# A change to a kernel

A Trainium2 kernel in raw Bass for eight cores. Each change is traced through the code before it is run; then its result is given, and at the end why.

## The inputs

The reference program's inputs, by name, type and shape, before any split over the cores:

~~~text
x: float32 [1, 16, 2048, 2048]
L0_conv_w: float32 [1, 16, 16]
L0_conv_qw1: float32 [1, 2048, 1, 2, 16]
L0_conv_qw2: float32 [1, 2048, 1, 2, 16]
L0_conv_kw1: float32 [1, 2048, 1, 2, 16]
L0_conv_kw2: float32 [1, 2048, 1, 2, 16]
L0_conv_qdd: float32 [1, 2048, 1, 16]
L0_conv_kdd: float32 [1, 2048, 1, 16]
L1_conv_qw1: float32 [1, 2048, 1, 2, 16]
L1_conv_qw2: float32 [1, 2048, 1, 2, 16]
L1_conv_kw1: float32 [1, 2048, 1, 2, 16]
L1_conv_kw2: float32 [1, 2048, 1, 2, 16]
L1_conv_qdd: float32 [1, 2048, 1, 16]
L1_conv_kdd: float32 [1, 2048, 1, 16]
L1_conv_w: float32 [1, 16, 16]
~~~

## The kernel

This version passes the check below.

~~~python
import itertools
from contextlib import ExitStack
import concourse.bass as bass
from concourse import mybir
ALU = mybir.AluOpType
ACT = mybir.ActivationFunctionType
AX = mybir.AxisListType
F32 = mybir.dt.float32
P = 128
LAYERS = 2
RANK = 2
CORES = 8
TB = 128
SB = 2
MATS = TB
BATCHES = TB // MATS
PIECES = 1
SIDE = 128
PAIRS = SIDE // SB
GROUP = 8
GROUPS = SIDE // GROUP
GROUP_PAIRS = GROUP // SB
STEP = 32
STEP_GROUPS = STEP // GROUP
STEP_PAIRS = STEP // SB
ROUNDS = SIDE // STEP
SLOTS = 3
RINGS = 2
K_SLOTS = 8
FIRSTS = RANK + 1
DEPTHS = {"dve": 3, "pool": 3}
WARMUPS = 20
PARTS = 2
EXTRA = 8
AHEAD = 5
LENT = 57
PHASES = (("k", 0), ("q", 0), ("q", 1), ("k", 1))
def build(nc, x, base, q_factors, k_factors, out):
    STRIPS, HALVES = x.shape[:2]
    M = base.shape[2]
    FACTORS = FIRSTS + RANK * M
    E = P // M
    BLOCKS = STRIPS // PAIRS
    PIECE = SIDE // E
    PIECE_PAIRS = PIECE // SB
    TILES = [(h, bl) for h in range(HALVES) for bl in range(BLOCKS)]
    STEPS = [(tile, p, r) for tile in range(len(TILES)) for p in range(len(PHASES)) for r in range(ROUNDS)]
    K_STEPS = [step for step, (_, p, _) in enumerate(STEPS) if PHASES[p][0] == "k"]
    assert x.shape[2] == 1 and TB == SIDE and STEP == 2 * PIECE
    early, late = range(PIECE), range(PIECE, STEP)
    items = {
        "dve": [("piece", (layer, bl)) for layer, bl in ((0, 0), (1, 0), (0, 1), (1, 1))],
        "pool": [("rows", (h, layer, r, those)) for h in range(HALVES) for layer in range(LAYERS)
                 for r in range(ROUNDS) for those in (early, late)],
    }
    SENT_STEPS = 2
    X_AT = (0, PAIRS + EXTRA)
    Y_AT = (PAIRS, EXTRA)
    AHEAD_CHUNKS = EXTRA // GROUP_PAIRS
    def falling(tile, p):
        return PHASES[p][0] == "k" and (tile + (p > 0)) % 2 == 1 and (tile, p) != (len(TILES) - 1, len(PHASES) - 1)
    def chunk(tile, p, b):
        return GROUPS - 1 - b if falling(tile, p) else b
    def in_order(step, slots):
        if falling(*STEPS[step][:2]):
            return range(STEP_GROUPS - slots.stop, STEP_GROUPS - slots.start)
        return slots
    def chunks_of(step):
        if step == 0:
            return [("dve", range(slot, slot + 1)) for slot in range(STEP_GROUPS)]
        tile, p, _ = STEPS[step - 1]
        if p % 2 == 0:
            return [("dve", in_order(step, slots)) for slots in (range(0, 2), range(2, 4))]
        chunks = [("act", range(0, 2)), ("pool", range(2, 3)), ("dve", range(3, 4))]
        if tile < BLOCKS:
            chunks = [("act", range(0, 3)), ("dve", range(3, 4))]
        return [(b, in_order(step, slots)) for b, slots in chunks]
    with ExitStack() as ctx:
        def sb(name, shape):
            return ctx.enter_context(nc.sbuf_tensor(name, shape, F32))
        def sem(name):
            return ctx.enter_context(nc.semaphore(name))
        region = sb("tile", [P, 2 * PAIRS + EXTRA, SIDE, SB])
        ring = sb("ring", [P, RINGS, STEP, M, E])
        q_table = sb("q_table", [P, LAYERS, ROUNDS, STEP, M])
        k_table = sb("k_table", [P, K_SLOTS, STEP, M])
        same_e = sb("same_e", [P, E])
        same_m = sb("same_m", [P, M])
        same_m_of_piece = sb("same_m_of_piece", [P, M])
        base_sb = sb("base_sb", [P, LAYERS, M])
        pool_factors = sb("pool_factors", [P, DEPTHS["pool"], PIECE, FACTORS])
        pool_diag = sb("pool_diag", [P, PIECE, M])
        def lend(first, *sizes):
            room = region[:, first:, :, :].rearrange("p a t w -> p (a t w)")
            ends = list(itertools.accumulate(sizes))
            return [room[:, end - size:end] for size, end in zip(sizes, ends)]
        columns = nc.dram_tensor("columns", [LAYERS, BLOCKS, E, M, PIECE * M], F32).ap()
        prod = ctx.enter_context(nc.psum_tensor("prod", [P, SLOTS, GROUP, P], F32))
        mask = ctx.enter_context(nc.psum_tensor("mask", [P, E], F32))
        idle = ctx.enter_context(nc.psum_tensor("idle", [P, PIECE * M], F32))
        to_all, first_factors, ident, warm = lend(PAIRS + LENT, E * P, PIECE * FACTORS, P, 1)
        *late_factors, dve_diag, pieces = lend(2 * PAIRS, *[PIECE * FACTORS] * 2, PIECE * M, 2 * PIECE * M)
        diags = {"dve": dve_diag.rearrange("p (r n) -> p r n", n=M), "pool": pool_diag}
        pieces = pieces.rearrange("p (i r n) -> p i r n", i=2, n=M)
        factors = {"dve": [f.rearrange("p (r f) -> p r f", f=FACTORS) for f in (first_factors, *late_factors)],
                   "pool": [pool_factors[:, i, :, :] for i in range(DEPTHS["pool"])]}
        def factors_of(b, i):
            return 1 if b == "dve" and i == DEPTHS[b] else i % DEPTHS[b]
        third = prod[:, SLOTS - 1, :, :].rearrange("p j t -> p (j t)")
        half_table, bank = PIECE * M, GROUP * P // 2
        sent_to = [idle[:, :half_table], third[:, :half_table],
                   third[:, bank:bank + half_table], third[:, bank + half_table:bank + 2 * half_table]]
        base_loaded = sem("base_loaded")
        x_loaded = [sem(f"x_loaded{c}") for c in range(GROUPS)]
        stored = [sem(f"stored{c}") for c in range(GROUPS)]
        factors_loaded = {b: [sem(f"{b}_factors_loaded{i}") for i in range(DEPTHS[b])] for b in items}
        ident_zero = sem("ident_zero")
        ident_ready = sem("ident_ready")
        masks_ready = sem("masks_ready")
        base_ready = sem("base_ready")
        warmed = sem("warmed")
        to_all_ready = sem("to_all_ready")
        sent = sem("sent")
        sent_copied = sem("sent_copied")
        multiplied_out = {b: sem(f"{b}_multiplied_out") for b in items}
        summed = {b: sem(f"{b}_summed") for b in items}
        built = {b: sem(f"{b}_built") for b in items}
        saved = [sem(f"saved{i}") for i in range(LAYERS * BLOCKS)]
        k_loaded = [sem(f"k_loaded{i}") for i in range(K_SLOTS)]
        filled = {b: [sem(f"{b}_filled{i}") for i in range(RINGS)] for b in ("dve", "act", "pool")}
        multiplied = sem("multiplied")
        act_evac = sem("act_evac")
        dve_evac = sem("dve_evac")
        part_multiplied = sem("part_multiplied")
        part_added = sem("part_added")
        def group(tile, p, b):
            return (tile * len(PHASES) + p) * GROUPS + b
        def evacuated(tile, p, b):
            return (act_evac, dve_evac)[p % 2], (tile * 2 + p // 2) * GROUPS + b + 1
        def filled_by(step, slot):
            b = next(b for b, slots in chunks_of(step) if slot in slots)
            before = sum(o == b for s in range(step % RINGS, step, RINGS) for o, _ in chunks_of(s))
            those = [slots for o, slots in chunks_of(step) if o == b]
            return filled[b][step % RINGS], before + next(i for i, slots in enumerate(those) if slot in slots) + 1
        def wait_spread(eng, step):
            for _, slots in chunks_of(step):
                eng.wait_ge(*filled_by(step, slots[0]))
        def built_by(b, kind, what):
            return built[b], items[b].index((kind, what)) + 1
        def k_slot(step):
            return K_STEPS.index(step) % K_SLOTS
        def k_loads(step):
            return K_STEPS.index(step) // K_SLOTS + (k_slot(step) >= SENT_STEPS)
        def table_of(step):
            tile, p, r = STEPS[step]
            kind, layer = PHASES[p]
            return k_table[:, k_slot(step), :, :] if kind == "k" else q_table[:, layer, r, :, :]
        def factor_dmas(b, i):
            return E if items[b][i][0] == "piece" else 1
        def factors_there(b, i):
            those = [o for o in range(i + 1) if factors_of(b, o) == factors_of(b, i)]
            return factors_loaded[b][factors_of(b, i)], sum(factor_dmas(b, o) for o in those) * 16
        def make(eng, b, i):
            kind, what = items[b][i]
            count = PIECE
            sums = i * (2 if kind == "rows" else 1)
            diag, factor = diags[b][:, :, :], factors[b][factors_of(b, i)]
            first = factor[:, :, :RANK].rearrange("p r (f o) -> p r f o", o=1).broadcast_to([P, count, RANK, M])
            of_diag = factor[:, :, RANK:FIRSTS].broadcast_to([P, count, M])
            second = factor[:, :, FIRSTS:].rearrange("p r (f n) -> p r f n", f=RANK)
            same = same_m_of_piece if kind == "piece" else same_m
            if kind == "piece":
                entries = pieces[:, i % 2, :, :]
            else:
                h, layer, r, those = what
                entries = q_table[:, layer, r, those.start:those.stop, :]
            eng.wait_ge(*factors_there(b, i))
            if i:
                eng.wait_ge(built[b], i)
            eng.tensor_tensor(diag, same[:, :].rearrange("p (o n) -> p o n", o=1).broadcast_to([P, count, M]),
                              of_diag, ALU.mult).then_inc(multiplied_out[b], 1)
            eng.tensor_tensor(second, second, first, ALU.mult).then_inc(multiplied_out[b], 1)
            if kind == "piece" and i >= 2:
                eng.wait_ge(saved[i - 2], 16)
                eng.wait_ge(sent, SENT_STEPS * 2)
            if kind == "rows":
                eng.wait_ge(base_ready, 1)
                eng.wait_ge(multiplied_out[b], i * 2 + 1)
                eng.tensor_tensor(diag, diag, base_sb[:, layer, :].rearrange("p (o n) -> p o n", o=1).broadcast_to(
                    [P, count, M]), ALU.add).then_inc(summed[b], 1)
                sums += 1
                if h:
                    wait_spread(eng, STEPS.index((h * BLOCKS - 1, PHASES.index(("q", layer)), r)))
            eng.wait_ge(multiplied_out[b], i * 2 + 2)
            eng.tensor_tensor(entries, second[:, :, 0, :], second[:, :, 1, :], ALU.add).then_inc(summed[b], 1)
            eng.wait_ge(summed[b], sums + 1)
            eng.tensor_tensor(entries, entries, diag, ALU.add).then_inc(built[b], 1)
        def ready_to_spread(eng, step, slots):
            tile, p, r = STEPS[step]
            if step >= RINGS:
                before = STEPS[step - RINGS]
                last = in_order(step - RINGS, slots)[-1]
                eng.wait_ge(multiplied, group(*before[:2], before[2] * STEP_GROUPS + last) + 1)
            if step == 0:
                eng.wait_ge(sent, slots[-1] * GROUP // PIECE + 1)
            elif step < SENT_STEPS:
                eng.wait_ge(sent_copied, step)
            elif PHASES[p][0] == "k":
                eng.wait_ge(k_loaded[k_slot(step)], k_loads(step) * 32)
            else:
                those = early if slots[-1] * GROUP < late.start else late
                eng.wait_ge(*built_by("pool", "rows", (TILES[tile][0], PHASES[p][1], r, those)))
        def matrices(slots):
            return slice(slots.start * GROUP, slots.stop * GROUP)
        def spread_e(step, slots, e):
            return ring[:, step % RINGS, matrices(slots), :, e], table_of(step)[:, matrices(slots), :]
        def spread_all(step, slots, of_e):
            shape, those = [P, len(slots) * GROUP, M, E], matrices(slots)
            table = table_of(step)[:, those, :]
            if step == 0:
                half = those.start // PIECE
                table = sent_to[half].rearrange("p (r n) -> p r n", n=M)[:, those.start - half * PIECE:
                                                                        those.stop - half * PIECE, :]
            return (ring[:, step % RINGS, those, :, :],
                    table.rearrange("p j (n o) -> p j n o", o=1).broadcast_to(shape),
                    of_e[:, :].rearrange("p (a b e) -> p a b e", a=1, b=1).broadcast_to(shape), ALU.mult)
        def tile_of(tile, p, b):
            kind, layer = PHASES[p]
            first = (Y_AT, X_AT)[layer][tile % 2]
            if kind == "k":
                first += chunk(tile, p, b) * GROUP_PAIRS
                return region[:, first:first + GROUP_PAIRS, :, :]
            return region[:, first:first + PAIRS, b * GROUP:(b + 1) * GROUP, :]
        def products(tile, p, b):
            v = prod[:, group(tile, p, b) % SLOTS, :, :]
            if PHASES[p][0] == "k":
                return v.rearrange("p (a w) t -> p a t w", w=SB)
            return v.rearrange("p t (a w) -> p a t w", w=SB)
        part_pairs = GROUP_PAIRS // PARTS
        def in_parts(tile, p, b):
            return group(tile, p, b) >= group(len(TILES), 0, 0) - SLOTS
        def parts_of(b):
            first = (b - (GROUPS - SLOTS)) * PARTS + 1
            return [(first + i, slice(i * part_pairs, (i + 1) * part_pairs)) for i in range(PARTS)]
        block = ctx.enter_context(nc.Block())
        def load_factors(eng, b, i, shares=range(E)):
            kind, what = items[b][i]
            before = [o for o in range(i) if factors_of(b, o) == factors_of(b, i)]
            if before:
                eng.wait_ge(built[b], before[-1] + 1)
            there, loaded = factors[b][factors_of(b, i)], factors_loaded[b][factors_of(b, i)]
            if kind == "rows":
                h, layer, r, those = what
                first = r * STEP + those.start
                eng.dma_start(there.rearrange("p r f -> p (r f)"),
                              q_factors[layer, h, 0][:, first * FACTORS:(first + PIECE) * FACTORS]
                              ).then_inc(loaded, 16)
            else:
                layer, bl = what
                for share in shares:
                    first = bl * PAIRS + share * PIECE_PAIRS
                    some = k_factors[layer, first:first + PIECE_PAIRS, 0, :, :].rearrange("a (m e) f -> e m a f", e=E)
                    eng.dma_start(there[share * M:(share + 1) * M, :, :].rearrange("p (a w) f -> p a (w f)", w=SB),
                                  some[0]).then_inc(loaded, 16)
        @block.sync
        def _(sp):
            def strips(of, tile, those):
                h, bl = TILES[tile]
                first = bl * PAIRS
                return of[first + those.start:first + those.stop, h, 0, :, :, :].rearrange("a p t w -> p a t w")
            def load_x(tile, b):
                c = chunk(tile, 0, b)
                those = slice(c * GROUP_PAIRS, (c + 1) * GROUP_PAIRS)
                first = X_AT[tile % 2] + those.start
                sp.dma_start(region[:, first:first + GROUP_PAIRS, :, :], strips(x, tile, those)
                             ).then_inc(x_loaded[b], 16)
            def store(tile, b):
                first = chunk(tile, 3, b) * GROUP_PAIRS
                if not in_parts(tile, 3, b):
                    sp.wait_ge(*evacuated(tile, 3, b))
                    sp.dma_start(strips(out, tile, slice(first, first + GROUP_PAIRS)), tile_of(tile, 3, b)
                                 ).then_inc(stored[b], 16)
                    return
                for n, part in parts_of(b):
                    sp.wait_ge(part_added, n)
                    sp.dma_start(strips(out, tile, slice(first + part.start, first + part.stop)),
                                 tile_of(tile, 3, b)[:, part, :, :]).then_inc(stored[b], 16)
            def save(n):
                layer, bl = items["dve"][n][1]
                sp.wait_ge(built["dve"], n + 1)
                sp.dma_start(columns[layer, bl].rearrange("e m f -> (e m) f"),
                             pieces[:, n % 2, :, :].rearrange("p r n -> p (r n)")).then_inc(saved[n], 16)
            def load_columns(i):
                step = K_STEPS[i]
                tile, p, r = STEPS[step]
                what = PHASES[p][1], TILES[tile][1]
                if i >= K_SLOTS:
                    wait_spread(sp, K_STEPS[i - K_SLOTS])
                sp.wait_ge(saved[items["dve"].index(("piece", what))], 16)
                for half in range(STEP // PIECE):
                    some = columns[what[0], what[1], (ROUNDS - 1 - r if falling(tile, p) else r) * (STEP // PIECE) + half]
                    sp.dma_start(k_table[:, i % K_SLOTS, half * PIECE:(half + 1) * PIECE, :].rearrange("p r n -> p (r n)"),
                                 some.rearrange("m (o f) -> m o f", o=1).broadcast_to([M, E, PIECE * M])
                                 ).then_inc(k_loaded[i % K_SLOTS], 16)
            def load_first_x(c):
                if c >= AHEAD:
                    sp.wait_ge(x_loaded[c - AHEAD], 16)
                load_x(0, c)
            load_factors(sp, "dve", 0, range(E // 2))
            for c in range(3):
                load_first_x(c)
            load_factors(sp, "pool", 0)
            sp.dma_start(base_sb[:, :, :], base.rearrange("l p n -> p l n")).then_inc(base_loaded, 16)
            save(0)
            load_first_x(3)
            load_first_x(4)
            load_columns(2)
            load_first_x(5)
            load_columns(3)
            load_factors(sp, "pool", 1)
            for c in range(6, GROUPS):
                load_first_x(c)
                if c in (9, 12):
                    load_factors(sp, "pool", c // 3 - 1)
            for i in range(4, 7):
                load_factors(sp, "pool", i)
            load_factors(sp, "dve", 1)
            load_factors(sp, "dve", 2)
            for i in range(7, 2 * LAYERS * ROUNDS):
                load_factors(sp, "pool", i)
            save(1)
            for i in range(K_SLOTS // 2, K_SLOTS):
                load_columns(i)
            load_factors(sp, "dve", 3)
            save(2)
            save(3)
            for step, (tile, p, r) in enumerate(STEPS):
                if p in (1, 2):
                    i = (2 * tile + p) * ROUNDS + r
                    if K_SLOTS <= i < len(K_STEPS):
                        load_columns(i)
                if p in (1, 2) and tile % BLOCKS == BLOCKS - 1 and tile + 1 < len(TILES):
                    for half in range(2):
                        load_factors(sp, "pool", ((TILES[tile + 1][0] * LAYERS + p - 1) * ROUNDS + r) * 2 + half)
                if p == 2 and r == ROUNDS - 1 and tile + 1 < len(TILES):
                    for b in range(AHEAD_CHUNKS):
                        if tile:
                            sp.wait_ge(stored[GROUPS - 1 - b], tile * 16)
                        load_x(tile + 1, b)
                if p == 3:
                    for b in range(r * STEP_GROUPS, (r + 1) * STEP_GROUPS):
                        if tile + 1 < len(TILES) and b + AHEAD_CHUNKS < GROUPS:
                            sp.wait_ge(multiplied, group(tile, p, b) + 1)
                            load_x(tile + 1, b + AHEAD_CHUNKS)
                        store(tile, b)
            for c in range(GROUPS):
                sp.wait_ge(stored[c], (len(TILES) + (PARTS - 1) * in_parts(len(TILES) - 1, 3, c)) * 16)
        @block.gpsimd
        def _(pool):
            pool.memset(ident[:, :], 0.0).then_inc(ident_zero, 1)
            pool.wait_ge(ident_zero, 1)
            pool.affine_select(out=ident[:, :], in_=ident[:, :], compare_op=ALU.not_equal, fill=1.0,
                               base=0, pattern=[[-1, P]], channel_multiplier=1).then_inc(ident_ready, 1)
            pool.wait_ge(masks_ready, 4)
            for i in range(len(items["pool"])):
                make(pool, "pool", i)
            for step in range(1, len(STEPS)):
                for b, slots in chunks_of(step):
                    if b == "pool":
                        ready_to_spread(pool, step, slots)
                        pool.tensor_tensor(*spread_all(step, slots, same_e)).then_inc(filled["pool"][step % RINGS], 1)
        @block.vector
        def _(dve):
            def spread(step):
                for b, slots in chunks_of(step):
                    if b == "dve":
                        ready_to_spread(dve, step, slots)
                        dve.tensor_tensor(*spread_all(step, slots, mask if step else same_e)).then_inc(filled["dve"][step % RINGS], 1)
            def evacuate(tile, p, b):
                there = tile_of(tile, p, b)
                if in_parts(tile, p, b):
                    for n, part in parts_of(b):
                        dve.wait_ge(part_multiplied, n)
                        dve.tensor_tensor(there[:, part, :, :], products(tile, p, b)[:, part, :, :],
                                          there[:, part, :, :], ALU.add).then_inc(part_added, 1)
                    return
                dve.wait_ge(multiplied, group(tile, p, b) + 1)
                dve.tensor_tensor(there, products(tile, p, b), there, ALU.add).then_inc(dve_evac, 1)
            dve.wait_ge(ident_ready, 1)
            dve.tensor_reduce(same_m[:, :], ident[:, :].rearrange("p (m e) -> p m e", e=E), AX.X, ALU.add
                              ).then_inc(masks_ready, 1)
            dve.tensor_reduce(same_e[:, :], ident[:, :].rearrange("p (m e) -> p e m", e=E), AX.X, ALU.add
                              ).then_inc(masks_ready, 1)
            dve.tensor_reduce(mask[:, :], ident[:, :].rearrange("p (m e) -> p e m", e=E), AX.X, ALU.add
                              ).then_inc(masks_ready, 1)
            dve.tensor_reduce(same_m_of_piece[:, :], ident[:, :].rearrange("p (e m) -> p m e", e=E), AX.X, ALU.add
                              ).then_inc(masks_ready, 1)
            dve.wait_ge(masks_ready, 4)
            dve.tensor_copy(to_all.rearrange("p (s e) -> p s e", e=E),
                            ident[:, :].rearrange("p (s o) -> p s o", o=1).broadcast_to([P, P, E])
                            ).then_inc(to_all_ready, 1)
            make(dve, "dve", 0)
            spread(0)
            dve.wait_ge(base_loaded, 16)
            dve.tensor_tensor(base_sb[:, :, :], base_sb[:, :, :],
                              same_m[:, :].rearrange("p (o n) -> p o n", o=1).broadcast_to([P, LAYERS, M]),
                              ALU.add).then_inc(base_ready, 1)
            for step, (tile, p, r) in enumerate(STEPS):
                if p % 2 == 0:
                    spread(step + 1)
                    if (tile, p) == (0, 2) and r < LAYERS * BLOCKS - 1:
                        make(dve, "dve", r + 1)
                    continue
                if r == 0:
                    dve.wait_ge(*evacuated(tile, p - 1, GROUPS - 1))
                for s in range(STEP_GROUPS):
                    evacuate(tile, p, r * STEP_GROUPS + s)
                    if s == 1 and step + 1 < len(STEPS):
                        spread(step + 1)
        @block.scalar
        def _(act):
            def spread(step):
                for b, slots in chunks_of(step):
                    if b == "act":
                        ready_to_spread(act, step, slots)
                        for e in range(E):
                            dst, src = spread_e(step, slots, e)
                            last = act.activation(dst, src, ACT.Copy, scale=same_e[:, e:e + 1])
                        last.then_inc(filled["act"][step % RINGS], 1)
            def evacuate(tile, p, b):
                if p == 0 and tile and b >= AHEAD_CHUNKS:
                    act.wait_ge(stored[b - AHEAD_CHUNKS], tile * 16)
                if group(tile, p, b) == LENT // GROUP_PAIRS:
                    act.wait_ge(built["dve"], 1)
                    act.wait_ge(sent, SENT_STEPS * 2)
                act.wait_ge(multiplied, group(tile, p, b) + 1)
                act.activation(tile_of(tile, p, b), products(tile, p, b), ACT.Copy).then_inc(act_evac, 1)
            load_factors(act, "dve", 0, range(E // 2, E))
            act.wait_ge(masks_ready, 4)
            act.activation(warm[:, :], same_e[:, :1], ACT.Copy).then_inc(warmed, 1)
            act.wait_ge(warmed, 1)
            act.wait_ge(sent, SENT_STEPS * 2)
            act.activation(k_table[:, 1, :, :].rearrange("p r n -> p (r n)"), third[:, bank:bank + 2 * half_table], ACT.Copy
                           ).then_inc(sent_copied, 1)
            for step, (tile, p, r) in enumerate(STEPS):
                if p % 2 == 0:
                    for s in range(STEP_GROUPS):
                        evacuate(tile, p, r * STEP_GROUPS + s)
                elif step + 1 < len(STEPS):
                    spread(step + 1)
        @block.tensor
        def _(pe):
            pe.wait_ge(ident_ready, 1)
            for j in range(WARMUPS):
                pe.matmul(idle[:, :P], ident[:, :], ident[:, :], start=True, stop=True)
            def send(step):
                if step == 0:
                    pe.wait_ge(to_all_ready, 1)
                    pe.wait_ge(*built_by("dve", "piece", (0, 0)))
                for half in range(2):
                    share = step * 2 + half
                    pe.matmul(sent_to[share], to_all[:, share * P:(share + 1) * P],
                              pieces[:, 0, :, :].rearrange("p r n -> p (r n)"),
                              start=True, stop=True).then_inc(sent, 1)
            send(0)
            for step, (tile, p, r) in enumerate(STEPS):
                kind, layer = PHASES[p]
                first = (X_AT, Y_AT)[layer][tile % 2]
                src = region[:, first:first + PAIRS, :, :]
                for s in range(STEP_GROUPS):
                    b = r * STEP_GROUPS + s
                    g = group(tile, p, b)
                    slot = in_order(step, range(s, s + 1))[0]
                    if s in [in_order(step, slots)[0] for _, slots in chunks_of(step)]:
                        pe.wait_ge(*filled_by(step, slot))
                    if g >= SLOTS:
                        pe.wait_ge(*evacuated(*divmod((g - SLOTS) // GROUPS, len(PHASES)), (g - SLOTS) % GROUPS))
                    if p == 0:
                        pe.wait_ge(x_loaded[b], tile * 16 + 16)
                    if p == 2:
                        pe.wait_ge(*evacuated(tile, 1, b))
                    if g == 1:
                        send(1)
                    if g == SLOTS - 1:
                        pe.wait_ge(*filled_by(0, STEP_GROUPS - 1))
                        pe.wait_ge(sent_copied, 1)
                    for j in range(GROUP):
                        at = chunk(tile, p, b) * GROUP + j
                        cols = src[:, at // SB, :, at % SB] if kind == "k" else src[:, :, at, :]
                        last = pe.matmul(prod[:, g % SLOTS, j, :], ring[:, step % RINGS, slot * GROUP + j, :, :].rearrange(
                            "p n e -> p (n e)"), cols, start=True, stop=True)
                        if in_parts(tile, p, b) and (j + 1) % (part_pairs * SB) == 0:
                            last.then_inc(part_multiplied, 1)
                    if not in_parts(tile, p, b):
                        last.then_inc(multiplied, 1)
def kernel(**inputs):
    import numpy as np
    import concourse.bacc as bacc
    from concourse.bass_utils import run_bass_kernel_spmd
    _, M, T, S = inputs["x"].shape
    E = P // M
    HALVES = T // E // TB
    STRIPS = S // CORES // SB
    arrays = [{} for _ in range(CORES)]
    nc = bacc.Bacc("TRN2", target_bir_lowering=False, num_devices=1)
    def dram(name, every):
        for core, a in enumerate(every):
            arrays[core][name] = a
        return nc.dram_tensor(name, every[0].shape, F32, kind="ExternalInput").ap()
    def layers(part):
        return np.stack([np.asarray(inputs[f"L{l}_conv_{part}"]) for l in range(LAYERS)]).squeeze()
    def own(a):
        return [np.ascontiguousarray(c) for c in a]
    xs = np.asarray(inputs["x"]).reshape(M, E, HALVES, BATCHES, MATS, CORES, STRIPS, SB)
    x = dram("x_tiles", own(xs.transpose(5, 6, 2, 3, 0, 1, 4, 7).reshape(CORES, STRIPS, HALVES, BATCHES, P, MATS, SB)))
    base = dram("base", [np.repeat(layers("w"), E, axis=1)] * CORES)
    def factors(kind):
        first = np.concatenate([layers(kind + "w1"), layers(kind + "dd")[:, :, None]], axis=2)
        second = layers(kind + "w2")
        first = first.transpose(3, 0, 1, 2)
        second = np.broadcast_to(second.reshape(1, *second.shape[:2], RANK * M), (*first.shape[:3], RANK * M))
        return np.concatenate([first, second], axis=3)
    q = factors("q").reshape(M, LAYERS, E, HALVES, PIECES, -1).transpose(1, 3, 4, 0, 2, 5)
    q_factors = dram("q_factors", [np.ascontiguousarray(q).reshape(LAYERS, HALVES, PIECES, P, -1)] * CORES)
    k = factors("k").reshape(M, LAYERS, CORES, STRIPS, PIECES, -1).transpose(2, 1, 3, 4, 0, 5)
    k_factors = dram("k_factors", own(np.repeat(k, E, axis=4)))
    out = nc.dram_tensor("out_tiles", x.shape, F32, kind="ExternalOutput").ap()
    build(nc, x, base, q_factors, k_factors, out)
    r = run_bass_kernel_spmd(nc, arrays, core_ids=list(range(CORES)))
    ys = np.stack([r.results[c]["out_tiles"] for c in range(CORES)])
    ys = ys.reshape(CORES, STRIPS, HALVES, BATCHES, M, E, MATS, SB).transpose(4, 5, 2, 3, 6, 0, 1, 7)
    return np.ascontiguousarray(ys).reshape(1, M, T, S)
~~~

## The check

Each version is built for the chip and then run in the instruction-level simulator with its race detector on. The run must end, and the outputs must be finite and agree with the reference within bounds. A version can fail by a data race, a semaphore race, a deadlock, NaN or inf, wrong values, a read of memory that it has not written, or a refusal by the build. The simulator fills memory that was never written with NaN and refuses most reads of bytes that still belong to an earlier tile.

## Change 1, to the kernel above

~~~diff
--- before.py
+++ after.py
@@ -6,7 +6,9 @@
 ACT = mybir.ActivationFunctionType
 AX = mybir.AxisListType
 F32 = mybir.dt.float32
-P = 128
+P = 64
+FULL = 128
+SIDES = FULL // P
 LAYERS = 2
 RANK = 2
 CORES = 8
@@ -20,6 +22,8 @@
 GROUP = 8
 GROUPS = SIDE // GROUP
 GROUP_PAIRS = GROUP // SB
+GROUP_ROWS = GROUP // SIDES
+HALF = SIDE // SIDES
 STEP = 32
 STEP_GROUPS = STEP // GROUP
 STEP_PAIRS = STEP // SB
@@ -40,17 +44,19 @@
     M = base.shape[2]
     FACTORS = FIRSTS + RANK * M
     E = P // M
+    ALL_E = SIDES * E
     BLOCKS = STRIPS // PAIRS
-    PIECE = SIDE // E
+    BANDS = HALVES // SIDES
+    PIECE = SIDE // ALL_E
     PIECE_PAIRS = PIECE // SB
-    TILES = [(h, bl) for h in range(HALVES) for bl in range(BLOCKS)]
+    TILES = [(h, bl) for h in range(BANDS) for bl in range(BLOCKS)]
     STEPS = [(tile, p, r) for tile in range(len(TILES)) for p in range(len(PHASES)) for r in range(ROUNDS)]
     K_STEPS = [step for step, (_, p, _) in enumerate(STEPS) if PHASES[p][0] == "k"]
     assert x.shape[2] == 1 and TB == SIDE and STEP == 2 * PIECE
     early, late = range(PIECE), range(PIECE, STEP)
     items = {
         "dve": [("piece", (layer, bl)) for layer, bl in ((0, 0), (1, 0), (0, 1), (1, 1))],
-        "pool": [("rows", (h, layer, r, those)) for h in range(HALVES) for layer in range(LAYERS)
+        "pool": [("rows", (h, layer, r, those)) for h in range(BANDS) for layer in range(LAYERS)
                  for r in range(ROUNDS) for those in (early, late)],
     }
     SENT_STEPS = 2
@@ -80,25 +86,25 @@
             return ctx.enter_context(nc.sbuf_tensor(name, shape, F32))
         def sem(name):
             return ctx.enter_context(nc.semaphore(name))
-        region = sb("tile", [P, 2 * PAIRS + EXTRA, SIDE, SB])
-        ring = sb("ring", [P, RINGS, STEP, M, E])
-        q_table = sb("q_table", [P, LAYERS, ROUNDS, STEP, M])
-        k_table = sb("k_table", [P, K_SLOTS, STEP, M])
-        same_e = sb("same_e", [P, E])
-        same_m = sb("same_m", [P, M])
-        same_m_of_piece = sb("same_m_of_piece", [P, M])
-        base_sb = sb("base_sb", [P, LAYERS, M])
-        pool_factors = sb("pool_factors", [P, DEPTHS["pool"], PIECE, FACTORS])
-        pool_diag = sb("pool_diag", [P, PIECE, M])
+        region = sb("tile", [FULL, 2 * PAIRS + EXTRA, SIDE, SB])
+        ring = sb("ring", [FULL, RINGS, STEP, M, E])
+        q_table = sb("q_table", [FULL, LAYERS, ROUNDS, STEP, M])
+        k_table = sb("k_table", [FULL, K_SLOTS, STEP, M])
+        same_e = sb("same_e", [FULL, E])
+        same_m = sb("same_m", [FULL, M])
+        same_m_of_piece = sb("same_m_of_piece", [FULL, M])
+        base_sb = sb("base_sb", [FULL, LAYERS, M])
+        pool_factors = sb("pool_factors", [FULL, DEPTHS["pool"], PIECE, FACTORS])
+        pool_diag = sb("pool_diag", [FULL, PIECE, M])
         def lend(first, *sizes):
             room = region[:, first:, :, :].rearrange("p a t w -> p (a t w)")
             ends = list(itertools.accumulate(sizes))
             return [room[:, end - size:end] for size, end in zip(sizes, ends)]
-        columns = nc.dram_tensor("columns", [LAYERS, BLOCKS, E, M, PIECE * M], F32).ap()
-        prod = ctx.enter_context(nc.psum_tensor("prod", [P, SLOTS, GROUP, P], F32))
-        mask = ctx.enter_context(nc.psum_tensor("mask", [P, E], F32))
-        idle = ctx.enter_context(nc.psum_tensor("idle", [P, PIECE * M], F32))
-        to_all, first_factors, ident, warm = lend(PAIRS + LENT, E * P, PIECE * FACTORS, P, 1)
+        columns = nc.dram_tensor("columns", [LAYERS, BLOCKS, M, ALL_E, PIECE * M], F32).ap()
+        prod = ctx.enter_context(nc.psum_tensor("prod", [FULL, SLOTS, SIDES, GROUP * SIDE // SIDES], F32))
+        mask = ctx.enter_context(nc.psum_tensor("mask", [FULL, E], F32))
+        idle = ctx.enter_context(nc.psum_tensor("idle", [FULL, PIECE * M], F32))
+        to_all, first_factors, ident, warm = lend(PAIRS + LENT, SENT_STEPS * 2 * FULL, PIECE * FACTORS, FULL, 1)
         *late_factors, dve_diag, pieces = lend(2 * PAIRS, *[PIECE * FACTORS] * 2, PIECE * M, 2 * PIECE * M)
         diags = {"dve": dve_diag.rearrange("p (r n) -> p r n", n=M), "pool": pool_diag}
         pieces = pieces.rearrange("p (i r n) -> p i r n", i=2, n=M)
@@ -106,8 +112,8 @@
                    "pool": [pool_factors[:, i, :, :] for i in range(DEPTHS["pool"])]}
         def factors_of(b, i):
             return 1 if b == "dve" and i == DEPTHS[b] else i % DEPTHS[b]
-        third = prod[:, SLOTS - 1, :, :].rearrange("p j t -> p (j t)")
-        half_table, bank = PIECE * M, GROUP * P // 2
+        third = prod[:, SLOTS - 1, :, :].rearrange("p a f -> p (a f)")
+        half_table, bank = PIECE * M, GROUP * SIDE // 2
         sent_to = [idle[:, :half_table], third[:, :half_table],
                    third[:, bank:bank + half_table], third[:, bank + half_table:bank + 2 * half_table]]
         base_loaded = sem("base_loaded")
@@ -156,7 +162,8 @@
             kind, layer = PHASES[p]
             return k_table[:, k_slot(step), :, :] if kind == "k" else q_table[:, layer, r, :, :]
         def factor_dmas(b, i):
-            return E if items[b][i][0] == "piece" else 1
+            kind, what = items[b][i]
+            return ALL_E if kind == "piece" else SIDES * (1, SIDES)[what[1]]
         def factors_there(b, i):
             those = [o for o in range(i + 1) if factors_of(b, o) == factors_of(b, i)]
             return factors_loaded[b][factors_of(b, i)], sum(factor_dmas(b, o) for o in those) * 16
@@ -165,8 +172,8 @@
             count = PIECE
             sums = i * (2 if kind == "rows" else 1)
             diag, factor = diags[b][:, :, :], factors[b][factors_of(b, i)]
-            first = factor[:, :, :RANK].rearrange("p r (f o) -> p r f o", o=1).broadcast_to([P, count, RANK, M])
-            of_diag = factor[:, :, RANK:FIRSTS].broadcast_to([P, count, M])
+            first = factor[:, :, :RANK].rearrange("p r (f o) -> p r f o", o=1).broadcast_to([FULL, count, RANK, M])
+            of_diag = factor[:, :, RANK:FIRSTS].broadcast_to([FULL, count, M])
             second = factor[:, :, FIRSTS:].rearrange("p r (f n) -> p r f n", f=RANK)
             same = same_m_of_piece if kind == "piece" else same_m
             if kind == "piece":
@@ -177,7 +184,7 @@
             eng.wait_ge(*factors_there(b, i))
             if i:
                 eng.wait_ge(built[b], i)
-            eng.tensor_tensor(diag, same[:, :].rearrange("p (o n) -> p o n", o=1).broadcast_to([P, count, M]),
+            eng.tensor_tensor(diag, same[:, :].rearrange("p (o n) -> p o n", o=1).broadcast_to([FULL, count, M]),
                               of_diag, ALU.mult).then_inc(multiplied_out[b], 1)
             eng.tensor_tensor(second, second, first, ALU.mult).then_inc(multiplied_out[b], 1)
             if kind == "piece" and i >= 2:
@@ -187,7 +194,7 @@
                 eng.wait_ge(base_ready, 1)
                 eng.wait_ge(multiplied_out[b], i * 2 + 1)
                 eng.tensor_tensor(diag, diag, base_sb[:, layer, :].rearrange("p (o n) -> p o n", o=1).broadcast_to(
-                    [P, count, M]), ALU.add).then_inc(summed[b], 1)
+                    [FULL, count, M]), ALU.add).then_inc(summed[b], 1)
                 sums += 1
                 if h:
                     wait_spread(eng, STEPS.index((h * BLOCKS - 1, PHASES.index(("q", layer)), r)))
@@ -215,7 +222,7 @@
         def spread_e(step, slots, e):
             return ring[:, step % RINGS, matrices(slots), :, e], table_of(step)[:, matrices(slots), :]
         def spread_all(step, slots, of_e):
-            shape, those = [P, len(slots) * GROUP, M, E], matrices(slots)
+            shape, those = [FULL, len(slots) * GROUP, M, E], matrices(slots)
             table = table_of(step)[:, those, :]
             if step == 0:
                 half = those.start // PIECE
@@ -230,12 +237,13 @@
             if kind == "k":
                 first += chunk(tile, p, b) * GROUP_PAIRS
                 return region[:, first:first + GROUP_PAIRS, :, :]
-            return region[:, first:first + PAIRS, b * GROUP:(b + 1) * GROUP, :]
+            there = region[:, first:first + PAIRS, :, :].rearrange("p k (a r) w -> p a k r w", a=SIDES)
+            return there[:, :, :, b * GROUP_ROWS:(b + 1) * GROUP_ROWS, :].rearrange("p a k r w -> p a k (r w)")
         def products(tile, p, b):
             v = prod[:, group(tile, p, b) % SLOTS, :, :]
             if PHASES[p][0] == "k":
-                return v.rearrange("p (a w) t -> p a t w", w=SB)
-            return v.rearrange("p t (a w) -> p a t w", w=SB)
+                return v.rearrange("p a (r k w) -> p k (a r) w", k=GROUP_PAIRS, w=SB)
+            return v.rearrange("p a (k c) -> p a k c", c=GROUP_ROWS * SB)
         part_pairs = GROUP_PAIRS // PARTS
         def in_parts(tile, p, b):
             return group(tile, p, b) >= group(len(TILES), 0, 0) - SLOTS
@@ -243,7 +251,7 @@
             first = (b - (GROUPS - SLOTS)) * PARTS + 1
             return [(first + i, slice(i * part_pairs, (i + 1) * part_pairs)) for i in range(PARTS)]
         block = ctx.enter_context(nc.Block())
-        def load_factors(eng, b, i, shares=range(E)):
+        def load_factors(eng, b, i, shares=range(ALL_E)):
             kind, what = items[b][i]
             before = [o for o in range(i) if factors_of(b, o) == factors_of(b, i)]
             if before:
@@ -251,10 +259,18 @@
             there, loaded = factors[b][factors_of(b, i)], factors_loaded[b][factors_of(b, i)]
             if kind == "rows":
                 h, layer, r, those = what
-                first = r * STEP + those.start
-                eng.dma_start(there.rearrange("p r f -> p (r f)"),
-                              q_factors[layer, h, 0][:, first * FACTORS:(first + PIECE) * FACTORS]
-                              ).then_inc(loaded, 16)
+                first = (r * STEP + those.start) // SIDES * FACTORS
+                some = q_factors[layer, h * SIDES:(h + 1) * SIDES, 0].rearrange("h p (b f) -> h p b f", b=SIDES)
+                some = some[:, :, :, first:first + PIECE // SIDES * FACTORS].rearrange("h p b (g f) -> h p b g f", g=PIECE // GROUP)
+                there = there.rearrange("p (g b r) f -> p b g (r f)", b=SIDES, r=GROUP_ROWS)
+                for half in range(SIDES):
+                    if layer == 0:
+                        eng.dma_start(there[:, half, :, :], some[:, :, half, :, :].rearrange("h p g f -> (h p) g f")
+                                      ).then_inc(loaded, 16)
+                        continue
+                    for side in range(SIDES):
+                        eng.dma_start(there[side * P:(side + 1) * P, half, :, :], some[half, :, side, :, :]
+                                      ).then_inc(loaded, 16)
             else:
                 layer, bl = what
                 for share in shares:
@@ -267,7 +283,8 @@
             def strips(of, tile, those):
                 h, bl = TILES[tile]
                 first = bl * PAIRS
-                return of[first + those.start:first + those.stop, h, 0, :, :, :].rearrange("a p t w -> p a t w")
+                return of[first + those.start:first + those.stop, h * SIDES:(h + 1) * SIDES, 0, :, :, :].rearrange(
+                    "a h p t w -> (h p) a t w")
             def load_x(tile, b):
                 c = chunk(tile, 0, b)
                 those = slice(c * GROUP_PAIRS, (c + 1) * GROUP_PAIRS)
@@ -288,7 +305,7 @@
             def save(n):
                 layer, bl = items["dve"][n][1]
                 sp.wait_ge(built["dve"], n + 1)
-                sp.dma_start(columns[layer, bl].rearrange("e m f -> (e m) f"),
+                sp.dma_start(columns[layer, bl].rearrange("m s f -> s m f"),
                              pieces[:, n % 2, :, :].rearrange("p r n -> p (r n)")).then_inc(saved[n], 16)
             def load_columns(i):
                 step = K_STEPS[i]
@@ -297,20 +314,23 @@
                 if i >= K_SLOTS:
                     wait_spread(sp, K_STEPS[i - K_SLOTS])
                 sp.wait_ge(saved[items["dve"].index(("piece", what))], 16)
-                for half in range(STEP // PIECE):
-                    some = columns[what[0], what[1], (ROUNDS - 1 - r if falling(tile, p) else r) * (STEP // PIECE) + half]
-                    sp.dma_start(k_table[:, i % K_SLOTS, half * PIECE:(half + 1) * PIECE, :].rearrange("p r n -> p (r n)"),
-                                 some.rearrange("m (o f) -> m o f", o=1).broadcast_to([M, E, PIECE * M])
+                first = (ROUNDS - 1 - r if falling(tile, p) else r) * (STEP // PIECE)
+                some = columns[what[0], what[1], :, first:first + STEP // PIECE, :].rearrange("m s f -> m (s f)")
+                for side in range(SIDES):
+                    sp.dma_start(k_table[side * P:(side + 1) * P, i % K_SLOTS, :, :].rearrange("p r n -> p (r n)"),
+                                 some.rearrange("m (o f) -> m o f", o=1).broadcast_to([M, E, STEP * M])
                                  ).then_inc(k_loaded[i % K_SLOTS], 16)
             def load_first_x(c):
                 if c >= AHEAD:
                     sp.wait_ge(x_loaded[c - AHEAD], 16)
                 load_x(0, c)
-            load_factors(sp, "dve", 0, range(E // 2))
+            load_factors(sp, "dve", 0, range(ALL_E // 2))
             for c in range(3):
                 load_first_x(c)
             load_factors(sp, "pool", 0)
-            sp.dma_start(base_sb[:, :, :], base.rearrange("l p n -> p l n")).then_inc(base_loaded, 16)
+            for side in range(SIDES):
+                sp.dma_start(base_sb[side * P:(side + 1) * P, :, :], base.rearrange("l p n -> p l n")
+                             ).then_inc(base_loaded, 16)
             save(0)
             load_first_x(3)
             load_first_x(4)
@@ -360,7 +380,7 @@
             pool.memset(ident[:, :], 0.0).then_inc(ident_zero, 1)
             pool.wait_ge(ident_zero, 1)
             pool.affine_select(out=ident[:, :], in_=ident[:, :], compare_op=ALU.not_equal, fill=1.0,
-                               base=0, pattern=[[-1, P]], channel_multiplier=1).then_inc(ident_ready, 1)
+                               base=0, pattern=[[-1, FULL]], channel_multiplier=1).then_inc(ident_ready, 1)
             pool.wait_ge(masks_ready, 4)
             for i in range(len(items["pool"])):
                 make(pool, "pool", i)
@@ -387,23 +407,25 @@
                 dve.wait_ge(multiplied, group(tile, p, b) + 1)
                 dve.tensor_tensor(there, products(tile, p, b), there, ALU.add).then_inc(dve_evac, 1)
             dve.wait_ge(ident_ready, 1)
-            dve.tensor_reduce(same_m[:, :], ident[:, :].rearrange("p (m e) -> p m e", e=E), AX.X, ALU.add
+            dve.tensor_reduce(same_m[:, :], ident[:, :].rearrange("p (i m e) -> p m i e", i=SIDES, e=E), AX.XY, ALU.add
                               ).then_inc(masks_ready, 1)
             dve.tensor_reduce(same_e[:, :], ident[:, :].rearrange("p (m e) -> p e m", e=E), AX.X, ALU.add
                               ).then_inc(masks_ready, 1)
             dve.tensor_reduce(mask[:, :], ident[:, :].rearrange("p (m e) -> p e m", e=E), AX.X, ALU.add
                               ).then_inc(masks_ready, 1)
-            dve.tensor_reduce(same_m_of_piece[:, :], ident[:, :].rearrange("p (e m) -> p m e", e=E), AX.X, ALU.add
+            dve.tensor_reduce(same_m_of_piece[:, :], ident[:, :].rearrange("p (s m) -> p m s", m=M), AX.X, ALU.add
                               ).then_inc(masks_ready, 1)
             dve.wait_ge(masks_ready, 4)
-            dve.tensor_copy(to_all.rearrange("p (s e) -> p s e", e=E),
-                            ident[:, :].rearrange("p (s o) -> p s o", o=1).broadcast_to([P, P, E])
-                            ).then_inc(to_all_ready, 1)
+            for side in range(SIDES):
+                some = ident[:, :SENT_STEPS * 2 * M].rearrange("p (s m o) -> p s m o", m=M, o=1)
+                there = to_all.rearrange("p (s i n) -> p s i n", i=SIDES, n=P)[:, :, side, :]
+                dve.tensor_copy(there.rearrange("p s (m e) -> p s m e", e=E),
+                                some.broadcast_to([FULL, SENT_STEPS * 2, M, E])).then_inc(to_all_ready, 1)
             make(dve, "dve", 0)
             spread(0)
-            dve.wait_ge(base_loaded, 16)
+            dve.wait_ge(base_loaded, SIDES * 16)
             dve.tensor_tensor(base_sb[:, :, :], base_sb[:, :, :],
-                              same_m[:, :].rearrange("p (o n) -> p o n", o=1).broadcast_to([P, LAYERS, M]),
+                              same_m[:, :].rearrange("p (o n) -> p o n", o=1).broadcast_to([FULL, LAYERS, M]),
                               ALU.add).then_inc(base_ready, 1)
             for step, (tile, p, r) in enumerate(STEPS):
                 if p % 2 == 0:
@@ -435,7 +457,7 @@
                     act.wait_ge(sent, SENT_STEPS * 2)
                 act.wait_ge(multiplied, group(tile, p, b) + 1)
                 act.activation(tile_of(tile, p, b), products(tile, p, b), ACT.Copy).then_inc(act_evac, 1)
-            load_factors(act, "dve", 0, range(E // 2, E))
+            load_factors(act, "dve", 0, range(ALL_E // 2, ALL_E))
             act.wait_ge(masks_ready, 4)
             act.activation(warm[:, :], same_e[:, :1], ACT.Copy).then_inc(warmed, 1)
             act.wait_ge(warmed, 1)
@@ -452,14 +474,14 @@
         def _(pe):
             pe.wait_ge(ident_ready, 1)
             for j in range(WARMUPS):
-                pe.matmul(idle[:, :P], ident[:, :], ident[:, :], start=True, stop=True)
+                pe.matmul(idle[:, :FULL], ident[:, :], ident[:, :], start=True, stop=True)
             def send(step):
                 if step == 0:
-                    pe.wait_ge(to_all_ready, 1)
+                    pe.wait_ge(to_all_ready, SIDES)
                     pe.wait_ge(*built_by("dve", "piece", (0, 0)))
                 for half in range(2):
                     share = step * 2 + half
-                    pe.matmul(sent_to[share], to_all[:, share * P:(share + 1) * P],
+                    pe.matmul(sent_to[share], to_all[:, share * FULL:(share + 1) * FULL],
                               pieces[:, 0, :, :].rearrange("p r n -> p (r n)"),
                               start=True, stop=True).then_inc(sent, 1)
             send(0)
@@ -485,10 +507,20 @@
                         pe.wait_ge(*filled_by(0, STEP_GROUPS - 1))
                         pe.wait_ge(sent_copied, 1)
                     for j in range(GROUP):
-                        at = chunk(tile, p, b) * GROUP + j
-                        cols = src[:, at // SB, :, at % SB] if kind == "k" else src[:, :, at, :]
-                        last = pe.matmul(prod[:, g % SLOTS, j, :], ring[:, step % RINGS, slot * GROUP + j, :, :].rearrange(
-                            "p n e -> p (n e)"), cols, start=True, stop=True)
+                        mat = ring[:, step % RINGS, slot * GROUP + j, :, :].rearrange("p n e -> p (n e)")
+                        for half in range(SIDES) if kind == "k" else [j // GROUP_ROWS]:
+                            for side in range(SIDES):
+                                here, other = (slice(i * P, (i + 1) * P) for i in (side, half))
+                                there = prod[other, g % SLOTS, side, :]
+                                if kind == "k":
+                                    at = chunk(tile, p, b) * GROUP + j
+                                    some = src[here, at // SB, half * HALF:(half + 1) * HALF, at % SB]
+                                    there = there.rearrange("p (r j) -> p r j", j=GROUP)[:, :, j]
+                                else:
+                                    at = b * GROUP_ROWS + j % GROUP_ROWS
+                                    some = src[here, :, half * HALF + at, :]
+                                    there = there.rearrange("p (k r w) -> p k r w", r=GROUP_ROWS, w=SB)[:, :, j % GROUP_ROWS, :]
+                                last = pe.matmul(there, mat[here, :], some, start=True, stop=True)
                         if in_parts(tile, p, b) and (j + 1) % (part_pairs * SB) == 0:
                             last.then_inc(part_multiplied, 1)
                     if not in_parts(tile, p, b):
~~~

### Trace

1. Hunks in order.
   - Constants: `P = 64`, `FULL = 128`, `SIDES = 2`, `GROUP_ROWS = 4`, `HALF = 64`.
   - Sizes: `ALL_E = SIDES * E`, `BANDS`, `PIECE = SIDE // ALL_E`, and `TILES` and `items` over bands.
   - SBUF tensors get 128 partitions through `FULL`. `columns` becomes [L, B, M, ALL_E, ..]. `prod` becomes [128, 3, 2, 512]. `to_all` shrinks.
   - `third` and `bank` are respelled. `factor_dmas` counts 2 or 4 for rows and 8 for pieces.
   - `make` and `spread_all` broadcast to `FULL`.
   - `tile_of` and `products` get new views.
   - `load_factors` for rows, `load_columns` and the base load are split by half or side, and `strips` and `save` get new patterns.
   - Masks and `to_all` are built for two sides. `to_all_ready` reaches 2 and `base_loaded` 32.
   - PE: warmups and `send` use `FULL`. The main loop issues 64×64 matmuls by `half` and `side`.

2. Shapes. The passing assert `STEP == 2 * PIECE` gives PIECE 16, so old E was 8 and M is 16. Now E = 64/16 = 4, ALL_E = 8 and PIECE = 128/8 = 16, so the assert holds. `HALVES = T // E // TB` doubles and `BANDS` halves it, so the tile count stands. The ring is 2·32·16·4 floats, half of before. The first `lend` uses 512+560+128+1 = 1201 floats of 15·256 = 3840. The late one is 1888 of 2048, as before.

3. Are the masks right? Partition is (side, m, e). `same_m` sums ident over i and e with `AX.XY`, giving 1 where the partition's m matches. `same_e` uses e=4 with m inferred as 32, giving p % 4. `same_m_of_piece` gives p % 16, fitting pieces laid out as (share, m). All are rebuilt before `masks_ready` reaches 4.

4. Does `send` deliver the right table? `to_all[k, s, i, m, e] = ident[k, s*16+m]`, so share s copies piece partition s*16+m to every (i, m, e). Two copies increment `to_all_ready`, and `pe.wait_ge(to_all_ready, SIDES)` matches. Shares 0..3 go to `idle` and the two banks of slot 2. Before group 2 writes slot 2, PE waits `filled_by(0, STEP_GROUPS - 1)` and `sent_copied`. That closes reuse.

5. Columns. `save` writes "m s f -> s m f", 8×16×256, from [128, 256] in (s, m) order, so element order agrees. `load_columns` reads [16, 2·256] for pieces `first` and `first+1`. The s and f steps merge (256 then 1). It is broadcast over E to 64 partitions per side. Two DMAs give 32, matching `k_loads(step) * 32`. Shapes that differ in rank but not in count were already used by the old broadcast load.

6. Row factors. In layer 0, group b needs ring entry j to hold time row half·64 + 4b + j%4 with half = j//4.
   - `there` is "(g b r)" with g=2, b=2, r=4. `first` is (r·32+those.start)//2 rows: 0, 8, 16, ..., 56 for the last. So the table row is g·8+half·4+r, as needed.
   - Layer 0 makes 2 DMAs and layer 1 makes 4. `SIDES * (1, SIDES)[what[1]]` says 2 and 4, with what[1] the layer.
   - Each reuse of a buffer first waits `built`, so partial counts from a later load cannot satisfy an earlier wait.
   - The first piece load sends 8 shares, 4 from sp and 4 from act. The wait is 128 for the first.
   - Base: two DMAs and a wait of 32.

7. Is the side/half exchange consistent? In layer 0, X has partition side = h and free half = time half. A matmul reads `src[here...]` at side and half, and writes `prod[other, slot, side, :]`. So Y has partition = time half and free = h. k and q both read X and go into Y with this same exchange, k copied and q added. Layer 1 reads Y with partition = time half and free = h, and its rows load uses `some[half, :, side]`, which is that layout. X then returns to the original layout for `strips`. Values are consistent.

8. Views. For k, `there` is [64, 64] with step 8 and offset j. `products` splits 512 into r=64, k=4, w=2, with j = 2k+w. (a r) merges since 64·8 = 512. For q, `there` is [64, 64, 2] and `some` is [64, 64, 2]. The tile view is [128, 2, 64, 8] against the same product shape. The q1 wait on `evacuated(tile, 1, b)` covers both halves' rows that q0 group b wrote.

9. Do two row tiles collide? Side 0 reads partitions 0..63 and writes bank 0 of the slot. Side 1 reads 64..127 and writes bank 1. The PSUM page of the Trainium skill forbids only different row tiles in one bank, and column tiles may share one. Hence no collision among PE writes. The increment on the last matmul is sound because the TensorE page gives matmul completion in program order, also across tiles.

10. Ordinary evacuation: DVE or ACT waits `multiplied` for the whole group, and PE returns to the slot only after `evacuated`. PE meanwhile writes another slot, hence other banks. That closes for all groups that are not in parts.

11. The last three groups are in parts: `group(tile, p, b) >= group(len(TILES), 0, 0) - SLOTS`, that is b = 13, 14, 15 of phase 3, kind k. PE increments `part_multiplied` when `(j + 1) % (part_pairs * SB) == 0`, so after j=3 and j=7. DVE does `dve.wait_ge(part_multiplied, n)`, then reads `products(tile, p, b)[:, part, :, :]`. Which banks does part 0 touch?
   - Before: j took 128 floats, so j 0..3 filled bank 0 of the slot and j 4..7 bank 1. DVE read bank 0 while PE wrote bank 1.
   - Now: bank is `side` and j is the innermost index at step 8. Part 0 (pairs 0, 1) reads offsets r·8+0..3 in both banks, on all 128 partitions.
   - After j=3's last matmul (half 1, side 1), PE goes straight to j=4. It writes `prod[0:64, slot, 0, 4::8]`, then bank 1, then the other 64 partitions, 16 matmuls in all up to j=7. No wait stands between them.

12. Follow b=13: `part_multiplied` becomes 1 after j=3, and DVE starts adding from both banks. PE is then writing j=4..7 in those same banks and quadrants. The columns are disjoint, but the PSUM page makes the hazard bank × quadrant, not address: a TensorE write beside a VectorE read is a collision and returns wrong data. Does anything else order them? The slot wait (`evacuated` of group g-3) comes only before j=0. No semaphore goes from `part_added` to PE. It stays open, and recurs for b=14 and b=15.

13. Remaining places: `store` waits `part_added` per part, and its pair slices match. Final `stored` counts are unchanged. The `warm`, `ident` and `to_all` bytes lie in Y pairs 57..61. They are overwritten only from group 14 on, after `built` 1 and `sent` 4. No cycle appears from the new counts.

14. Weighing: tables, layouts and counts trace correctly. The one fault found is in the last three groups, where half-group evacuation no longer coincides with a bank. Between j=3 and j=7 PE has 16 matmuls to run, so overlap with the DVE read is expected on any ordinary schedule. Forecast: an unordered PSUM bank conflict between TensorE and VectorE. The remaining doubt is whether the detector judges by bank or by exact bytes.

Verdict before the run: it fails with a data race (chance of passing: 17 in 100).

### Result

The version failed with a data race.

~~~text
RaceCondition: Single-core race (core 0)
WRITE(tile) without proper synchronization with prior op READ(tile) that updates saved3 to 16, but this WRITE only waited on saved3 >= 0. Both are SDMA packets (numbered per (queue, engine) ring, over the whole run, in the order their producers registered them): prior is packets on HWDGE queue of SP (qSPDynamicHW) engines 0,1,2,3,4,5,6,7 (#109 on engine 0); current is packets on HWDGE queue of SP (qSPDynamicHW) engines 0,1,2,3,4,5,6,7,8,9,10,11,12,13,14,15 (#118 on engine 0): the two DMAs spray these bytes over their engines differently (or the simulator does not know which engine moves which  [cut]
Prior Instruction I-196 :  SP DMACopy wait:S[dve_built]>=4 out=[dt.float32@columns_set+98304:[[256, 8], [2048, 16], [1, 256]]] in=[dt.float32@tile_set+34400:[[34816, 128], [1, 1], [1, 256]]] queue=qSPDynamicHW mode=Copy oob_is_err=True cce_op=AluOpType.bypass single_packet=False ant_dge_precooked=False  update:S[saved3]+=16
Current Instruction I-219 :  SP DMACopy out=[dt.float32@tile_set+33792:[[34816, 128], [256, 4], [1, 256]]] in=[dt.float32@x_tiles_set+8126464:[[256, 128], [65536, 4], [1, 256]]] queue=qSPDynamicHW mode=Copy oob_is_err=True cce_op=AluOpType.bypass single_packet=False ant_dge_precooked=True  update:S[x_loaded0]+=16
~~~

## Trying a fix

The prior line is `save(3)`: it reads `pieces[:, 1]`, elements 34400 to 34655, on SP engines 0 to 7. The current line is `load_x(1, 0)`: chunk 15 fills pairs 132 to 135, elements 33792 to 34815, over 16 engines. SP waits only for `saved[2]` before it. The change's `"m s f -> s m f"` makes 8 the outer size, so the save no longer sprays as the load does; ring order then cannot protect the read. The message is cut after this. A repair can wait for `saved3` at 16 before tile 1's loads; there the new layout of `columns` stays. The other piece reuses already wait. Separately, steps 11 and 12 leave each early part read in banks that PE still writes, so `evacuate` should wait for its group's last part.

~~~diff
--- before.py
+++ after.py
@@ -367,4 +367,6 @@
                         if tile:
                             sp.wait_ge(stored[GROUPS - 1 - b], tile * 16)
+                        else:
+                            sp.wait_ge(saved[-1], 16)
                         load_x(tile + 1, b)
                 if p == 3:
@@ -401,5 +403,5 @@
                 if in_parts(tile, p, b):
                     for n, part in parts_of(b):
-                        dve.wait_ge(part_multiplied, n)
+                        dve.wait_ge(part_multiplied, parts_of(b)[-1][0])
                         dve.tensor_tensor(there[:, part, :, :], products(tile, p, b)[:, part, :, :],
                                           there[:, part, :, :], ALU.add).then_inc(part_added, 1)
~~~

The full count on `saved[-1]` proves that the last piece was read before its bytes are loaded over. `save(3)` is issued earlier and needs nothing from tile 1, so no cycle arises. The part waits become 2, 4 and 6, all reached by PE without help from that group's evacuation, and `part_added` keeps its counts. No space is added. The remaining risk is a later fault in the new views or transfers that this race hid. Chance of passing: 77 in 100.

The patched version passed the check.

The run confirms the patch as a whole; neither hunk was tested alone, and it was not run on a chip. The `saved[-1]` wait cures the reported race by completion. The try's "SP waits only for `saved[2]` before it" is false: between `save(3)` and the load SP also waits for spreads, and for `saved[0]` and `saved[1]` earlier. The second hunk gives up overlap between PE's later half-group and DVE's addition.

## Why change 1 failed

The rule that decides the case is in the DMA page of the Trainium skill: the engine count k divides the slowest dims of both patterns, and nothing orders DMAs across engines. Before the change the save destination was `"e m f -> (e m) f"`, with outer size 128, so both DMAs likely spread over the engines alike. On one ring a later packet's write comes after an earlier packet's read, and that protected the piece with no wait.

A chip could be harmed too: the load may overwrite the last piece before it is read, giving wrong columns.

The trace in hindsight. The forecast of a data race was right, but by another cause: steps 11 and 12 decided it on PSUM banks in the last three groups, while the report is an SBUF conflict of two SP DMAs at the end of tile 0's phase 2. Step 5 checked the element order of `save`, not its engine count, and step 13 did not revisit the load over the pieces. The PSUM suspicion was not put to the check: the first run stopped earlier, and the patched version already holds the longer wait. By the PSUM page's bank × quadrant rule it is sound.

To carry over. When a DMA's access pattern is reshaped, recompute how many engines it uses and recheck every later DMA that reuses its source bytes without waiting for its semaphore: same-queue order of read before write holds only where the same engine moves the same bytes.
